# A change to a kernel

A Trainium2 kernel in raw Bass. Each change is traced through the code before it is run; then its result is given, and at the end why.

## The inputs

From the reference program:

~~~python
kernel_name = 'mk_seq_postln_d1_jaxref_r4_c802eb'
_drawn_inputs = setup_inputs
def setup_inputs(seed: int=0):
    np.random.seed(seed)
    _w = jnp.asarray
    def _L0_attn_setup():
        import jax, jax.numpy as jnp
        import numpy as np
        import math
        D_MODEL = 512
        NUM_HEADS = 16
        HEAD_DIM = D_MODEL // NUM_HEADS
        key = jax.random.key(seed)
        k_x, k_wqkv, k_bqkv, k_wo, k_bo = jax.random.split(key, 5)
        B, S = (2, 512)
        scale = 1.0 / math.sqrt(D_MODEL)
        return {'x': jax.random.normal(k_x, (B, S, D_MODEL), dtype=jnp.float32), 'w_qkv': jax.random.normal(k_wqkv, (3 * D_MODEL, D_MODEL), dtype=jnp.float32) * scale, 'b_qkv': jax.random.normal(k_bqkv, (3 * D_MODEL,), dtype=jnp.float32) * 0.01, 'w_out': jax.random.normal(k_wo, (D_MODEL, D_MODEL), dtype=jnp.float32) * scale, 'b_out': jax.random.normal(k_bo, (D_MODEL,), dtype=jnp.float32) * 0.01}
    _L0_attn_in = _L0_attn_setup()
    def _L0_ffn_setup():
        import jax, jax.numpy as jnp
        import numpy as np
        @jax.custom_vjp
        def ste_sign(x):
            return jnp.sign(x)
        def _ste_fwd(x):
            return (jnp.sign(x), None)
        def _ste_bwd(_, g):
            return (g,)
        ste_sign.defvjp(_ste_fwd, _ste_bwd)
        D_MODEL = 512
        D_HIDDEN = 2048
        key = jax.random.key(seed)
        k_x, k_up, k_dn = jax.random.split(key, 3)
        x = jax.random.normal(k_x, (2, 512, D_MODEL), dtype=jnp.float32)
        up_weight = jax.random.normal(k_up, (D_HIDDEN, D_MODEL), dtype=jnp.float32) * 0.02
        down_weight = jax.random.normal(k_dn, (D_MODEL, D_HIDDEN), dtype=jnp.float32) * 0.02
        up_scale = jnp.ones((D_HIDDEN,), dtype=jnp.float32)
        down_scale = jnp.ones((D_MODEL,), dtype=jnp.float32)
        output_scale = jnp.ones((1,), dtype=jnp.float32)
        return {'x': x, 'up_weight': up_weight, 'down_weight': down_weight, 'up_scale': up_scale, 'down_scale': down_scale, 'output_scale': output_scale}
    _L0_ffn_in = _L0_ffn_setup()
    _d = {'L0_attn_x': _L0_attn_in['x'], 'L0_attn_w_qkv': _L0_attn_in['w_qkv'], 'L0_attn_b_qkv': _L0_attn_in['b_qkv'], 'L0_attn_w_out': _L0_attn_in['w_out'], 'L0_attn_b_out': _L0_attn_in['b_out'], 'L0_ffn_up_weight': _L0_ffn_in['up_weight'], 'L0_ffn_down_weight': _L0_ffn_in['down_weight'], 'L0_ffn_up_scale': _L0_ffn_in['up_scale'], 'L0_ffn_down_scale': _L0_ffn_in['down_scale'], 'L0_ffn_output_scale': _L0_ffn_in['output_scale']}
    _x0 = _d['L0_attn_x']
    _d['L0_attn_x'] = jax.random.normal(jax.random.fold_in(jax.random.key(seed), 1), (2, 1024, 512), dtype=_x0.dtype)
    del _x0
    return _d
def setup_inputs(seed=0):
    import zlib
    import numpy as np
    out = dict(_drawn_inputs(seed))
    spreads = {'L0_ffn_up_scale': (1.0, 0.2), 'L0_ffn_down_scale': (1.0, 0.2)}
    factors = {'L0_attn_b_qkv': 6.112, 'L0_attn_b_out': 6.961}
    for name, (base, spread) in spreads.items():
        noise = np.random.default_rng([zlib.crc32(name.encode()), seed]).standard_normal(out[name].shape)
        drawn = base * np.exp(spread * noise) if base else spread * noise
        out[name] = jnp.asarray(drawn.astype(out[name].dtype))
    for name, factor in factors.items():
        out[name] = (out[name] * factor).astype(out[name].dtype)
    return out
~~~

## The kernel

This version passes the check below. Parts that the changes do not touch are left out, as marked.

~~~python
import numpy as np
import concourse.bass as bass
from concourse import mybir
from contextlib import ExitStack
FP32 = mybir.dt.float32
FP32R = mybir.dt.float32r
BF16 = mybir.dt.bfloat16
ALU = mybir.AluOpType
ACT = mybir.ActivationFunctionType
AXIS_X = mybir.AxisListType.X
P = 128
BATCH, SEQ, D, HEADS, FF = 2, 1024, 512, 16, 2048
HD = D // HEADS
TOKENS = BATCH * SEQ
DC = D // P
GROUPS = D // P
GH = P // HD
HALF = 512
NHALF = SEQ // HALF
QT = SEQ // P
STEPS = BATCH * GROUPS
SCALE = float(HD) ** -0.5
NEG = -3.0e38
EPS = 1e-5
PIECES = [(f, j, h) for f in range(NHALF) for j in range(4 * (f + 1)) for h in range(GH)]
NP = len(PIECES)
RING = 8
DIAG = [n for n, (f, j, h) in enumerate(PIECES) if j >= 4 * f]
ND = len(DIAG)
UNITS = [(h, i, c) for h in range(GH) for i in range(QT) for c in range(i // 4 + 1)]
NU = len(UNITS)
NC_ = 6
PROJ = [(0, 0), (1, 0), (0, 1), (1, 1), (2, 0), (2, 1)]
PARTS = [(0, 0), (1, 0), (0, 1)]
NJOBS = 9
CH = TOKENS // HALF
TT = HALF // P
HM = FF // P
class Multiples:
    def __init__(self, eng, i):
        self.eng, self.i, self.kept = eng, i, {}
    def __call__(self, k):
        if isinstance(self.i, int) or k == 1:
            return self.i * k
        if k not in self.kept:
            self.kept[k] = self.eng.snap(self.i * k)
        return self.kept[k]
class Step:
    def __init__(self, g, off):
        self.g, self.off, self.slot = g, off, off % 2
        self.batch, self.group = off % 2, g(1) + off // 2
        self.leading = isinstance(g(1), int) and g(1) == 0
    def count(self, per, more=0):
        return self.g(2 * per) + (self.off * per + more)
def wait(eng, sem, value):
    if not isinstance(value, int) or value > 0:
        eng.wait_ge(sem, value)
def piece_cols(n):
    f, j, _ = PIECES[n]
    lo = max(HALF * f, P * j)
    return lo, HALF * (f + 1) - lo, lo - HALF * f
def pv_slot(n):
    return n // GH * GH + (7 if PIECES[n][0] == 0 else 10)
SLOTS = pv_slot(NP - 1) + 1
def plan(attend, maxima, project, prep=0, lead=False):
    at = [[] for _ in range(SLOTS)]
    if attend:
        for n in range(NP):
            at[n].append(("score", n))
            at[pv_slot(n)].append(("pv", n))
        at[pv_slot(15)].append(("norm", 0))
        at[SLOTS - 1].append(("norm", 1))
    if maxima:
        at[0].append(("vturn", 0))
        at[3].append(("vturn", 1))
        first, last = (2, 43) if attend else (0, 30)
        for u in range(NU):
            at[first + u * (last - first) // NU].append(("max", u))
        at[last + 2].append(("shift", 0))
    if project:
        at[0].insert(0, ("load_w", 0))
        for c in range(DC):
            at[6 + c].append(("split_w", c))
        first, width = (12, 6.0) if attend else (10, 5.0)
        for k in range(NC_):
            for m in range(12):
                at[int(first + width * k + m * 0.38)].append(("proj", 12 * k + m))
            at[int(first + width * k + 11 * 0.38)].append(("spill", k))
        at[NP].append(("stack", 0))
    if lead:
        for n in range(2 * DC):
            at[12 + 4 * n].append(("second_x", n))
    if prep:
        for k in (range(0, 4) if prep == 1 else range(4, NJOBS)):
            s = 8 * k + 8 if prep == 1 else 8 * (k - 4)
            at[s].append(("job", k))
            for q in range(4):
                at[s + 6 + 2 * q].append(("sign", 4 * k + q))
    return [x for slot in at for x in slot]
def build(nc, x_rows, x_cols, w_qkv, b_qkv, w_out, b_out, up_w, down_w, up_s, down_s, out_s, out):
    top = ExitStack()
    with top:
        def sem(name):
            return top.enter_context(nc.semaphore(name))
        def sb(ctx, name, shape, dt, side=None):
            return ctx.enter_context(nc.sbuf_tensor(name, shape, dt, side=side))
        def pb(ctx, name, shape):
            return ctx.enter_context(nc.psum_tensor(name, shape, FP32))
        heads_dram = nc.dram_tensor("heads_t", [GROUPS, P, TOKENS], FP32, kind="Internal").ap()
# ... lines 110 to 118 left out
        s_wl = sem("w_low_ready")
        s_proj = sem("projection_done")
        s_spill = sem("projection_copied")
        s_lo = sem("qk_low_ready")
        s_stack = [sem(f"stack_filled{h}") for h in range(GH)]
        s_vt = sem("v_turned")
        s_vc = sem("v_ready")
        s_unit = sem("unit_scores_ready")
        s_max = sem("unit_max_ready")
# ... lines 128 to 133 left out
        s_exp = sem("probs_ready")
        s_mask = sem("probs_masked")
        s_pv = sem("probs_used")
        s_rc = sem("row_sum_inverted")
        s_norm = sem("heads_normalized")
        s_st = [sem(f"heads_stored{f}") for f in range(NHALF)]
# ... lines 140 to 143 left out
        stack = sb(left, "stack", [P, 2, 2, GH, SEQ], FP32R)
        v_cols = sb(left, "v_cols", [P, 2, SEQ], FP32)
        v_rows = sb(left, "v_rows", [P, 2, QT, P], FP32)
        probs = sb(left, "probs", [P, RING, HALF], FP32)
        inv_sum = sb(left, "inv_sum", [P, HALF], FP32)
        heads_sb = sb(left, "heads_sb", [P, NHALF, HALF], FP32)
        causal = sb(left, "causal", [P, HALF], BF16)
        ident = sb(left, "ident", [P, P], FP32)
        ones = sb(left, "ones", [P, HD], FP32)
        maxes = sb(left, "maxes", [P, 2, GH * QT], FP32)
# ... lines 154 to 161 left out
        parts = sb(right, "parts", [P, 4, SEQ], FP32R, "right")
        qk_full = sb(right, "qk_full", [P, HALF], FP32, "right")
        pa = ExitStack()
        ps_proj = pb(pa, "ps_proj", [P, HALF])
        ps_turn = pb(pa, "ps_turn", [P, HALF])
        ps_unit = [pb(pa, f"ps_unit{i}", [P, HALF]) for i in range(2)]
        ps_score = [pb(pa, f"ps_score{i}", [P, HALF]) for i in range(2)]
        ps_heads = pb(pa, "ps_heads", [P, HALF])
        ps_sum = pb(pa, "ps_sum", [P, HALF])
        def proj_bank(st, k):
            return ps_heads if st.leading and k % 2 else ps_proj
        def raw_piece(b, n):
            f, c = n // DC, n % DC
            return c, b * SEQ + f * HALF, probs[:, n, :]
# ... lines 176 to 237 left out
        A_LOOP = GROUPS - 1
        def steps(eng, run):
            first, last = Multiples(eng, 0), Multiples(eng, A_LOOP)
            run(Step(first, -2), plan(False, False, True, lead=True))
            run(Step(first, -1), plan(False, True, True))
            with eng.Fori(0, A_LOOP) as i:
                g = Multiples(eng, i)
                run(Step(g, 0), plan(True, True, True))
                run(Step(g, 1), plan(True, True, True))
            run(Step(last, 0), plan(True, True, False, 1))
            run(Step(last, 1), plan(True, False, False, 2))
        def wait_apart(eng, sem, value):
            wait(eng, sem, value)
            if not isinstance(value, int):
                eng.sem_inc(s_passed, 1)
# ... lines 253 to 267 left out
        LEAD = [("fetch", 0)] + [(w, i) for i in range(TT) for w in ("attn", "ln1")] + [("turn", i) for i in range(TT)]
        def chunks(eng, run):
            run(Multiples(eng, -1), LEAD)
            with eng.Fori(0, CH - 1) as i:
                run(Multiples(eng, i), chunk_plan(True))
            run(Multiples(eng, CH - 1), chunk_plan(False))
        @block.sync
        def _(sp):
            def load_x(b, n):
                c, t0, dst = raw_piece(b, n)
                if b == 1:
                    wait(sp, s_xh, n + 1)
                    wait(sp, s_xl, n + 1)
                sp.dma_start(dst, x_cols[c * P:(c + 1) * P, t0:t0 + HALF]).then_inc(s_x[n], 16)
            for s in s_st + s_os:
                sp.sem_inc(s, 16)
# ... lines 284 to 291 left out
            def run(st, todo):
                mx, pr = Step(st.g, st.off + 1), Step(st.g, st.off + 2)
                for what, n in todo:
                    if what == "load_w" and st.slot == 0 and not (st.leading and st.off == -2):
                        grp = pr.group
                        wait_apart(sp, s_wl, pr.count(DC // 2))
                        sp.dma_start(w_raw[:, :, :, :],
                                     w_qkv[bass.ds(grp, 1)].rearrange("a p c t e -> (a p) c t e")).then_inc(s_wd, 16)
                    if what == "stack":
                        wait_apart(sp, s_spill, pr.count(NC_, 4))
                        wait_apart(sp, s_lo, pr.count(4, 4))
                        if not st.leading:
                            wait_apart(sp, s_score, st.count(NP, NP))
                        for h in range(GH):
                            rows = slice(h * HD, (h + 1) * HD)
                            for quad, pair in enumerate((slice(0, 3, 2), slice(1, 3), slice(0, 4, 3))):
                                sp.dma_start(stack[quad * HD:(quad + 1) * HD, pr.slot, :, h, :].bitcast(FP32),
                                             parts[rows, pair, :].bitcast(FP32)).then_inc(s_stack[h], 16)
                    if what == "shift":
                        wait_apart(sp, s_mh, mx.count(1, 1))
                        wait(sp, s_ml, mx.count(1, 1))
                        for r, part in ((96, shift_h), (97, shift_l)):
                            sp.dma_start(stack[r:r + 1, mx.slot, 1, :, :].rearrange("a h (i q) -> a (h i) q", q=P)
                                         .bitcast(FP32), part[:, :].bitcast(FP32)).then_inc(s_md, 16)
                    if what == "norm":
                        wait_apart(sp, s_norm, st.count(NHALF, n + 2))
                        t0 = st.batch * SEQ + n * HALF
                        sp.dma_start(heads_dram[bass.ds(st.group, 1), :, t0:t0 + HALF].rearrange("a p t -> (a p) t"),
                                     heads_sb[:, n, :]).then_inc(s_st[n], 16)
                    if what == "job":
                        if n == 0:
                            wait(sp, s_proj, NC_ * STEPS)
                            for h in range(GH):
                                wait(sp, s_stack[h], 3 * 16 * STEPS)
                        wait(sp, s_sign, 4 * (n - 1))
                        if n == 2:
                            wait(sp, s_wol, 1)
                        src = w_out if n == 0 else (up_w if n < 5 else down_w)[(n - 1) % 4]
                        sp.dma_start(raw[:, n % 2, :], src).then_inc(s_raw[n % 2], 16)
            steps(sp, run)
            sp.wait_ge(s_norm, NHALF * STEPS + 1)
            for f in range(NHALF):
                sp.wait_ge(s_st[f], 16 * STEPS + 16)
            sp.dma_start(b_out_sb[:, :], b_out.partition_broadcast(P)).then_inc(s_c2, 16)
            sp.dma_start(gain[:, :], down_s.partition_broadcast(P)).then_inc(s_c2, 16)
            sp.dma_start(gain_one[:, :], out_s.partition_broadcast(P)).then_inc(s_c2, 16)
            sp.dma_start(up_scale[:, :], up_s).then_inc(s_c2, 16)
            def run2(t, todo):
                def nt(k):
                    return t(k) + k
# ... lines 342 to 357 left out
        def _(pool):
            nc.gpsimd.memset(ident[:, :], 0.0).then_inc(s_const, 1)
            nc.gpsimd.memset(causal[:, :], 0.0).then_inc(s_const, 1)
            nc.gpsimd.memset(ones[:, :], 1.0).then_inc(s_const, 1)
            nc.gpsimd.memset(maxes[:, :, :], NEG).then_inc(s_const, 1)
            pool.wait_ge(s_const, 4)
            nc.gpsimd.memset(stack[96:98, :, 0, :, :].bitcast(FP32), 1.0).then_inc(s_const, 1)
            pool.wait_ge(s_const, 5)
            nc.gpsimd.affine_select(out=ident[:, :], in_=ident[:, :], compare_op=ALU.not_equal, fill=1.0, base=0,
                                    pattern=[[-1, P]], channel_multiplier=1).then_inc(s_const, 1)
            nc.gpsimd.affine_select(out=causal[:, HALF - P:], in_=causal[:, HALF - P:], compare_op=ALU.is_ge, fill=NEG,
                                    base=0, pattern=[[-1, P]], channel_multiplier=1).then_inc(s_const, 1)
            def run(st, todo):
                pr = Step(st.g, st.off + 2)
                diag = 0
                for what, n in todo:
                    if what == "split_w" and st.slot == 0:
                        pool.wait_ge(s_wh, pr.group + 1)
                        nc.gpsimd.tensor_tensor(ws[1][:, n, :, :], w_raw[:, n, :, :], ws[0][:, n, :, :].bitcast(FP32),
                                                ALU.subtract).then_inc(s_wl, 1)
                    if what == "second_x":
                        c, t0, src = raw_piece(1, n)
                        pool.wait_ge(s_xh, 2 * DC + n + 1)
                        nc.gpsimd.tensor_tensor(xs[1][:, c, t0:t0 + HALF], src,
                                                xs[0][:, c, t0:t0 + HALF].bitcast(FP32),
                                                ALU.subtract).then_inc(s_xlp, 1)
                    if what == "spill" and n < 4:
                        t, f = PROJ[n]
                        wait(pool, s_spill, pr.count(NC_, n + 1))
                        nc.gpsimd.tensor_tensor(parts[:, 3 - 2 * t, f * HALF:(f + 1) * HALF], qk_full[:, :],
                                                parts[:, 2 - 2 * t, f * HALF:(f + 1) * HALF].bitcast(FP32),
                                                ALU.subtract).then_inc(s_lo, 1)
                    if what == "score" and n in DIAG:
                        wait_apart(pool, s_exp, st.count(NP, n + 1))
                        tile = probs[:, n % RING, 0:P]
                        nc.gpsimd.affine_select(out=tile, in_=tile, compare_op=ALU.is_ge, fill=0.0, base=0,
                                                pattern=[[1, P]], channel_multiplier=-1).then_inc(s_mask, 1)
                    if what == "sign" and n == 3:
                        wait(pool, s_sign, 4)
                        nc.gpsimd.tensor_tensor(wo[1][:, :, :], raw[:, 0, :].rearrange("p (c e) -> p c e", c=DC),
                                                wo[0][:, :, :].bitcast(FP32), ALU.subtract).then_inc(s_wol, 1)
            steps(pool, run)
            pool.wait_ge(s_norm, NHALF * STEPS + 1)
            nc.gpsimd.memset(ident2[:, :], 0.0).then_inc(s_c3, 1)
            nc.gpsimd.memset(eps[:, :], EPS).then_inc(s_c3, 1)
            pool.wait_ge(s_c3, 2)
            nc.gpsimd.affine_select(out=ident2[:, :], in_=ident2[:, :], compare_op=ALU.not_equal, fill=1.0, base=0,
                                    pattern=[[-1, P]], channel_multiplier=1).then_inc(s_c3, 1)
            pool.wait_ge(s_c2, 64)
            def run2(t, todo):
                def nt(k):
                    return t(k) + k
                for what, n in todo:
                    if what == "fetch":
                        for i in range(TT):
                            pool.wait_ge(s_xt[i], nt(16) + 16)
                            nc.gpsimd.tensor_tensor(x_tile[:, i, :], x_tile[:, i, :], b_out_sb[:, :],
                                                    ALU.add).then_inc(s_xb, 1)
                    if what == "up":
                        pool.wait_ge(s_hdh, t(HM) + n + 1)
                        if n >= 3:
                            pool.wait_ge(s_dn, t(HM) + n - 2)
                        nc.gpsimd.tensor_tensor(hid[1][:, n % 3, :], hid_raw[:, n % 2, :],
                                                hid[0][:, n % 3, :].bitcast(FP32), ALU.subtract).then_inc(s_hdl, 1)
            chunks(pool, run2)
        @block.scalar
        def _(act):
            def x_high(b, n):
                c, t0, src = raw_piece(b, n)
                act.wait_ge(s_x[n], 16 * (b + 1))
                nc.scalar.activation(xs[0][:, c, t0:t0 + HALF], src, ACT.Copy).then_inc(s_xh, 1)
            for n in range(8):
                x_high(0, n)
            act.wait_ge(s_bias, 16)
            def run(st, todo):
                mx, pr = Step(st.g, st.off + 1), Step(st.g, st.off + 2)
                if st.leading and st.off == -1:
                    act.wait_ge(s_xlp, 8)
                for what, n in todo:
                    if what == "second_x":
                        x_high(1, n)
                    if what == "spill":
                        t, f = PROJ[n]
                        bank = proj_bank(st, n)
                        bias = bias_g[:, pr.slot, t:t + 1]
                        act.wait_ge(s_proj, pr.count(NC_, n + 1))
                        if n == 0:
                            for h in range(GH):
                                wait(act, s_stack[h], pr.count(3 * 16))
                            nc.scalar.activation(bias_g[:, pr.slot, :],
                                                 bias_sb[:, bass.ds(pr.group, 1), :].rearrange("p a t -> p (a t)"),
                                                 ACT.Copy).then_inc(s_bias, 1)
                            act.wait_ge(s_bias, pr.count(1, 17))
                        if t < 2:
                            wait(act, s_lo, pr.count(4, n))
                            nc.scalar.activation(parts[:, 2 - 2 * t, f * HALF:(f + 1) * HALF], bank[:, :], ACT.Identity,
                                                 bias=bias)
                            nc.scalar.activation(qk_full[:, :], bank[:, :], ACT.Identity,
                                                 bias=bias).then_inc(s_spill, 1)
                        else:
                            wait(act, s_vt, pr.count(2, -2))
                            nc.scalar.activation(v_cols[:, pr.slot, f * HALF:(f + 1) * HALF], bank[:, :],
                                                 ACT.Identity, bias=bias).then_inc(s_spill, 1)
                    if what == "vturn":
                        act.wait_ge(s_vt, mx.count(2, n + 1))
                        nc.scalar.activation(v_rows[:, mx.slot, 4 * n:4 * n + 4, :],
                                             ps_turn[:, :].rearrange("p (j e) -> p j e", j=4),
                                             ACT.Copy).then_inc(s_vc, 1)
                    if what == "shift":
                        wait(act, s_md, mx.count(32))
                        act.wait_ge(s_mt, mx.count(1, 1))
                        nc.scalar.activation(shift_h[:, :], ps_turn[0:GH * QT, 0:P], ACT.Copy,
                                             scale=-1.0).then_inc(s_mh, 1)
                    if what == "score":
                        _, width, _ = piece_cols(n)
                        off = P if width == P else 0
                        act.wait_ge(s_score, st.count(NP, n + 1))
                        if n >= RING:
                            act.wait_ge(s_pv, st.count(NP, n - RING + 1))
                        nc.scalar.activation(probs[:, n % RING, 0:width], ps_score[n % 2][:, off:off + width],
                                             ACT.Exp, scale=SCALE).then_inc(s_exp, 1)
                    if what == "sign":
                        k, q = n // 4, n % 4
                        act.wait_ge(s_raw[k % 2], 16 * (k // 2 + 1))
                        src = raw[:, k % 2, q * HALF:(q + 1) * HALF]
                        if k == 0:
                            nc.scalar.activation(wo[0][:, q, :], src, ACT.Copy).then_inc(s_sign, 1)
                        elif k < 5:
                            nc.scalar.activation(up_sb[:, 4 * (k - 1) + q, :, :],
                                                 src.rearrange("p (c e) -> p c e", c=DC), ACT.Sign).then_inc(s_sign, 1)
                        else:
                            nc.scalar.activation(down_sb[:, 4 * (k - 5) + q, :], src, ACT.Sign).then_inc(s_sign, 1)
# ... lines 490 to 493 left out
                def nt(k):
                    return t(k) + k
# ... lines 496 to 525 left out
        def _(dve):
            for s in (s_norm, s_z, s_o):
                dve.sem_inc(s, 1)
            for n in range(8):
                c, t0, src = raw_piece(0, n)
                if n == 0:
                    dve.wait_ge(s_wd, 16)
                    nc.vector.tensor_copy(ws[0][:, :, :, :], w_raw[:, :, :, :]).then_inc(s_wh, 1)
                dve.wait_ge(s_xh, n + 1)
                nc.vector.tensor_tensor(xs[1][:, c, t0:t0 + HALF], src, xs[0][:, c, t0:t0 + HALF].bitcast(FP32),
                                        ALU.subtract).then_inc(s_xl, 1)
            dve.wait_ge(s_const, 7)
            def run(st, todo):
                mx, pr = Step(st.g, st.off + 1), Step(st.g, st.off + 2)
                for what, n in todo:
                    if what == "split_w" and n == 0 and st.slot == 0 and not (st.leading and st.off == -2):
                        dve.wait_ge(s_wd, pr.count(8, 16))
                        dve.wait_ge(s_proj, pr.count(NC_))
                        nc.vector.tensor_copy(ws[0][:, :, :, :], w_raw[:, :, :, :]).then_inc(s_wh, 1)
                    if what == "max":
                        h, i, c = UNITS[n]
                        col = h * QT + i
                        wait_apart(dve, s_unit, mx.count(NU, n + 1))
                        if c == i // 4:
                            width = P * (i % 4 + 1)
                            nc.vector.tensor_tensor_reduce(ps_unit[n % 2][:, 0:width], ps_unit[n % 2][:, 0:width],
                                                           causal[:, HALF - width:], 1.0, NEG, ALU.add, ALU.max,
                                                           maxes[:, 0, col:col + 1]).then_inc(s_max, 1)
                        else:
                            nc.vector.tensor_reduce(maxes[:, 1, col:col + 1], ps_unit[n % 2][:, :], AXIS_X,
                                                    ALU.max).then_inc(s_max, 1)
                    if what == "shift":
                        dve.wait_ge(s_max, mx.count(NU, NU))
                        wait(dve, s_mt, mx.count(1))
                        nc.vector.tensor_tensor(row_max[:, :], maxes[:, 0, :], maxes[:, 1, :], ALU.max).then_inc(s_mc, 1)
                        wait(dve, s_md, mx.count(32))
                        dve.wait_ge(s_mh, mx.count(1, 1))
                        nc.vector.scalar_tensor_tensor(out=shift_l[:, :], in0=ps_turn[0:GH * QT, 0:P], scalar=-1.0,
                                                       in1=shift_h[:, :].bitcast(FP32), op0=ALU.mult,
                                                       op1=ALU.subtract).then_inc(s_ml, 1)
                    if what == "norm":
                        dve.wait_ge(s_pv, st.count(NP, NP if n else 16))
                        nc.vector.reciprocal(inv_sum[:, :], ps_sum[:, :]).then_inc(s_rc, 1)
                        dve.wait_ge(s_rc, st.count(NHALF, n + 1))
                        dve.wait_ge(s_st[n], st.count(16, 16))
                        nc.vector.tensor_tensor(heads_sb[:, n, :], ps_heads[:, :], inv_sum[:, :],
                                                ALU.mult).then_inc(s_norm, 1)
            steps(dve, run)
            dve.wait_ge(s_c2, 64)
            dve.wait_ge(s_norm, NHALF * STEPS + 1)
            nc.vector.tensor_scalar(gain[:, :], gain[:, :], gain_one[:, 0:1], None, ALU.mult).then_inc(s_gain, 1)
            dve.wait_ge(s_gain, 1)
            def layer_norm(src, dst, k, steps_done, base, sq, sq_count, done):
                nc.vector.bn_stats(stats[:, k, :], src).then_inc(steps_done, 1)
                wait_apart(dve, steps_done, base + 1)
                nc.vector.bn_aggr(moments[:, k, :], stats[:, k, :]).then_inc(steps_done, 1)
                dve.wait_ge(sq, sq_count)
                nc.vector.reciprocal(rstd[:, k, :], std[:, k, :]).then_inc(steps_done, 1)
                dve.wait_ge(steps_done, base + 3)
                nc.vector.tensor_scalar(dst, src, moments[:, k, 0:1], rstd[:, k, :], ALU.subtract,
                                        ALU.mult).then_inc(done, 1)
            def run2(t, todo):
                def nt(k):
                    return t(k) + k
                for what, n in todo:
# ... lines 591 to 610 left out
                    if what == "up":
                        dve.wait_ge(s_hr, t(HM) + n + 1)
                        if n >= 3:
                            dve.wait_ge(s_dn, t(HM) + n - 2)
                        nc.vector.tensor_copy(hid[0][:, n % 3, :], hid_raw[:, n % 2, :]).then_inc(s_hdh, 1)
                    if what == "ln2":
                        if n == 0:
                            dve.wait_ge(s_dn, t(HM) + HM)
                        dve.wait_ge(s_o, t(TT) + n + 1)
                        nc.vector.tensor_tensor(z_sb[:, :], ps_down[n][:, :], gain[:, :], ALU.mult).then_inc(s_z, 1)
                        dve.wait_ge(s_z, t(2 * TT) + 2 * n + 2)
                        if n == 0:
                            dve.wait_ge(s_keep, t(1) + 1)
                        nc.vector.tensor_tensor(z_sb[:, :], z_sb[:, :], h1_keep[:, n, :], ALU.add).then_inc(s_z, 1)
                        dve.wait_ge(s_z, t(2 * TT) + 2 * n + 3)
                        dve.wait_ge(s_os[n % 2], t(32) + 16 * (n // 2) + 16)
# ... lines 627 to 630 left out
        def _(pe):
            pe.wait_ge(s_const, 7)
            def run(st, todo):
                mx, pr = Step(st.g, st.off + 1), Step(st.g, st.off + 2)
                diag = 0
                for what, n in todo:
                    if what == "proj":
                        k, m = n // 12, n % 12
# ... lines 639 to 645 left out
                        if st.leading and k in (0, 2):
                            sems = (s_xh, s_xl) if pr.batch == 0 else (s_xh, s_xlp)
                            if m < DC:
                                pe.wait_ge(s_xh, 8 * pr.batch + 4 * f + c + 1)
                            if m >= 2 * DC:
                                pe.wait_ge(sems[1], 4 * f + c + 1)
                        if m == 0 and k >= (2 if st.leading else 1):
                            pe.wait_ge(s_spill, pr.count(NC_, k - 1 if st.leading else k))
                        mm = nc.tensor.matmul(proj_bank(st, k)[:, :], ws[wp][:, c, t, :], xs[xp][:, c, t0:t0 + HALF],
                                              start=(m == 0), stop=(m == 11))
                        if m == 11:
                            mm.then_inc(s_proj, 1)
                    if what == "vturn":
                        pe.wait_ge(s_spill, mx.count(NC_, 5 + n))
                        if n == 0:
                            wait(pe, s_ml, mx.count(1))
                        else:
                            pe.wait_ge(s_vc, mx.count(2, 1))
                        for j in range(4):
                            mm = nc.tensor.transpose(ps_turn[:, j * P:(j + 1) * P],
# ... lines 666 to 668 left out
                    if what == "max":
                        h, i, c = UNITS[n]
                        width = P * (i % 4 + 1) if c == i // 4 else HALF
                        if n == 0 or UNITS[n - 1][0] != h:
                            pe.wait_ge(s_stack[h], mx.count(3 * 16, 3 * 16))
                        if n >= 2:
                            pe.wait_ge(s_max, mx.count(NU, n - 1))
                        nc.tensor.matmul(ps_unit[n % 2][:, 0:width], stack[0:96, mx.slot, 1, h, i * P:(i + 1) * P],
                                         stack[0:96, mx.slot, 0, h, c * HALF:c * HALF + width],
                                         start=True, stop=True).then_inc(s_unit, 1)
                    if what == "shift":
                        pe.wait_ge(s_mc, mx.count(1, 1))
                        pe.wait_ge(s_vc, mx.count(2, 2))
                        nc.tensor.transpose(ps_turn[0:GH * QT, 0:P], row_max[:, :], ident[:, :]).then_inc(s_mt, 1)
                    if what == "score":
                        f, j, h = PIECES[n]
                        lo, width, _ = piece_cols(n)
# ... lines 686 to 688 left out
                        if n >= 2:
                            pe.wait_ge(s_exp, st.count(NP, n - 1))
                        nc.tensor.matmul(ps_score[n % 2][:, 0:width + off],
                                         stack[0:98, st.slot, 0, h, j * P:(j + 1) * P],
                                         stack[0:98, st.slot, 1, h, lo - off:lo + width],
                                         start=True, stop=True).then_inc(s_score, 1)
                    if what == "pv":
                        f, j, h = PIECES[n]
                        _, width, at = piece_cols(n)
                        rows = slice(h * HD, (h + 1) * HD)
                        if j == 0 and h == 0:
                            pe.wait_ge(s_norm, st.count(NHALF, f + 1))
                        if n in DIAG:
                            diag += 1
                            pe.wait_ge(s_mask, st.count(ND, diag))
                        else:
                            pe.wait_ge(s_exp, st.count(NP, n + 1))
                        last = j == 4 * f + 3
                        nc.tensor.matmul(ps_heads[rows, at:at + width], v_rows[:, st.slot, j, rows],
                                         probs[:, n % RING, 0:width], start=(j == 0), stop=last,
                                         tile_position=(0, h * HD))
                        nc.tensor.matmul(ps_sum[rows, at:at + width], ones[:, :], probs[:, n % RING, 0:width],
                                         start=(j == 0), stop=last, tile_position=(0, h * HD)).then_inc(s_pv, 1)
            steps(pe, run)
            pe.wait_ge(s_sign, 4 * NJOBS)
            pe.wait_ge(s_wol, 1)
            pe.wait_ge(s_c3, 3)
            def run2(t, todo):
                def nt(k):
                    return t(k) + k
                for what, n in todo:
                    if what == "attn":
                        if n == 0:
                            pe.wait_ge(s_hlo, nt(1) + 1)
                        wait(pe, s_y, nt(TT) + n)
                        for m in range(3 * DC):
                            (wp, xp), c = PARTS[m // DC], m % DC
# ... lines 726 to 728 left out
                    if what == "turn":
                        pe.wait_ge(s_h1, nt(TT) + n + 1)
                        wait(pe, s_tl, nt(TT) + n)
                        for c in range(DC):
                            mm = nc.tensor.transpose(ps_turn2[:, c * P:(c + 1) * P], h1[:, n, c * P:(c + 1) * P],
# ... lines 734 to 755 left out
def kernel(L0_attn_x, L0_attn_w_qkv, L0_attn_b_qkv, L0_attn_w_out, L0_attn_b_out, L0_ffn_up_weight,
# ... lines 757 to 776 left out
    args = [nc.dram_tensor(name, a.shape, FP32, kind="ExternalInput").ap() for name, a in arrays.items()]
    out = nc.dram_tensor("out", (TOKENS, D), FP32, kind="ExternalOutput").ap()
# ... lines 779 to 782 left out
~~~

## The check

Each version is built for the chip and then run in the instruction-level simulator with its race detector on. The run must end, and the outputs must be finite and agree with the reference within bounds. A version can fail by a data race, a semaphore race, a deadlock, NaN or inf, wrong values, a read of memory that it has not written, or a refusal by the build. The simulator fills memory that was never written with NaN and refuses most reads of bytes that still belong to an earlier tile.

## Change 1, to the kernel above

~~~diff
--- before.py
+++ after.py
@@ -59,21 +59,24 @@
     f, j, _ = PIECES[n]
     lo = max(HALF * f, P * j)
     return lo, HALF * (f + 1) - lo, lo - HALF * f
-def pv_slot(n):
-    return n // GH * GH + (7 if PIECES[n][0] == 0 else 10)
-SLOTS = pv_slot(NP - 1) + 1
+PV_LAG = 6
+SLOTS = NP - GH + PV_LAG + 2
 def plan(attend, maxima, project, prep=0, lead=False):
     at = [[] for _ in range(SLOTS)]
     if attend:
         for n in range(NP):
             at[n].append(("score", n))
-            at[pv_slot(n)].append(("pv", n))
-        at[pv_slot(15)].append(("norm", 0))
-        at[SLOTS - 1].append(("norm", 1))
+        for g in range(NP // GH):
+            at[GH * g + PV_LAG].append(("pv", g))
+            at[GH * g + PV_LAG + 1].append(("sum", g))
+            f, j, _ = PIECES[GH * g]
+            if j == 4 * f + 3:
+                for q in range(4):
+                    at[min(GH * g + PV_LAG + 1 + q // 2, SLOTS - 1)].append(("norm", 4 * f + q))
     if maxima:
         at[0].append(("vturn", 0))
-        at[3].append(("vturn", 1))
-        first, last = (2, 43) if attend else (0, 30)
+        at[1].append(("vturn", 1))
+        first, last = (4, 42) if attend else (0, 30)
         for u in range(NU):
             at[first + u * (last - first) // NU].append(("max", u))
         at[last + 2].append(("shift", 0))
@@ -81,7 +84,7 @@
         at[0].insert(0, ("load_w", 0))
         for c in range(DC):
             at[6 + c].append(("split_w", c))
-        first, width = (12, 6.0) if attend else (10, 5.0)
+        first, width = (8, 5.7) if attend else (2 if maxima else 10, 5.0)
         for k in range(NC_):
             for m in range(12):
                 at[int(first + width * k + m * 0.38)].append(("proj", 12 * k + m))
@@ -119,6 +122,7 @@
         s_wl = sem("w_low_ready")
         s_proj = sem("projection_done")
         s_spill = sem("projection_copied")
+        s_qk = sem("qk_high_ready")
         s_lo = sem("qk_low_ready")
         s_stack = [sem(f"stack_filled{h}") for h in range(GH)]
         s_vt = sem("v_turned")
@@ -163,8 +167,8 @@
         qk_full = sb(right, "qk_full", [P, HALF], FP32, "right")
         pa = ExitStack()
         ps_proj = pb(pa, "ps_proj", [P, HALF])
-        ps_turn = pb(pa, "ps_turn", [P, HALF])
-        ps_unit = [pb(pa, f"ps_unit{i}", [P, HALF]) for i in range(2)]
+        ps_turn = ps_proj
+        ps_unit = [pb(pa, f"ps_unit{i}", [P, HALF]) for i in range(3)]
         ps_score = [pb(pa, f"ps_score{i}", [P, HALF]) for i in range(2)]
         ps_heads = pb(pa, "ps_heads", [P, HALF])
         ps_sum = pb(pa, "ps_sum", [P, HALF])
@@ -298,7 +302,7 @@
                         sp.dma_start(w_raw[:, :, :, :],
                                      w_qkv[bass.ds(grp, 1)].rearrange("a p c t e -> (a p) c t e")).then_inc(s_wd, 16)
                     if what == "stack":
-                        wait_apart(sp, s_spill, pr.count(NC_, 4))
+                        wait_apart(sp, s_qk, pr.count(4, 4))
                         wait_apart(sp, s_lo, pr.count(4, 4))
                         if not st.leading:
                             wait_apart(sp, s_score, st.count(NP, NP))
@@ -313,11 +317,12 @@
                         for r, part in ((96, shift_h), (97, shift_l)):
                             sp.dma_start(stack[r:r + 1, mx.slot, 1, :, :].rearrange("a h (i q) -> a (h i) q", q=P)
                                          .bitcast(FP32), part[:, :].bitcast(FP32)).then_inc(s_md, 16)
-                    if what == "norm":
-                        wait_apart(sp, s_norm, st.count(NHALF, n + 2))
-                        t0 = st.batch * SEQ + n * HALF
+                    if what == "norm" and n % 4 == 3:
+                        f = n // 4
+                        wait_apart(sp, s_norm, st.count(QT, n + 2))
+                        t0 = st.batch * SEQ + f * HALF
                         sp.dma_start(heads_dram[bass.ds(st.group, 1), :, t0:t0 + HALF].rearrange("a p t -> (a p) t"),
-                                     heads_sb[:, n, :]).then_inc(s_st[n], 16)
+                                     heads_sb[:, f, :]).then_inc(s_st[f], 16)
                     if what == "job":
                         if n == 0:
                             wait(sp, s_proj, NC_ * STEPS)
@@ -329,7 +334,7 @@
                         src = w_out if n == 0 else (up_w if n < 5 else down_w)[(n - 1) % 4]
                         sp.dma_start(raw[:, n % 2, :], src).then_inc(s_raw[n % 2], 16)
             steps(sp, run)
-            sp.wait_ge(s_norm, NHALF * STEPS + 1)
+            sp.wait_ge(s_norm, QT * STEPS + 1)
             for f in range(NHALF):
                 sp.wait_ge(s_st[f], 16 * STEPS + 16)
             sp.dma_start(b_out_sb[:, :], b_out.partition_broadcast(P)).then_inc(s_c2, 16)
@@ -369,7 +374,6 @@
                                     base=0, pattern=[[-1, P]], channel_multiplier=1).then_inc(s_const, 1)
             def run(st, todo):
                 pr = Step(st.g, st.off + 2)
-                diag = 0
                 for what, n in todo:
                     if what == "split_w" and st.slot == 0:
                         pool.wait_ge(s_wh, pr.group + 1)
@@ -383,7 +387,7 @@
                                                 ALU.subtract).then_inc(s_xlp, 1)
                     if what == "spill" and n < 4:
                         t, f = PROJ[n]
-                        wait(pool, s_spill, pr.count(NC_, n + 1))
+                        wait(pool, s_qk, pr.count(4, n + 1))
                         nc.gpsimd.tensor_tensor(parts[:, 3 - 2 * t, f * HALF:(f + 1) * HALF], qk_full[:, :],
                                                 parts[:, 2 - 2 * t, f * HALF:(f + 1) * HALF].bitcast(FP32),
                                                 ALU.subtract).then_inc(s_lo, 1)
@@ -397,7 +401,7 @@
                         nc.gpsimd.tensor_tensor(wo[1][:, :, :], raw[:, 0, :].rearrange("p (c e) -> p c e", c=DC),
                                                 wo[0][:, :, :].bitcast(FP32), ALU.subtract).then_inc(s_wol, 1)
             steps(pool, run)
-            pool.wait_ge(s_norm, NHALF * STEPS + 1)
+            pool.wait_ge(s_norm, QT * STEPS + 1)
             nc.gpsimd.memset(ident2[:, :], 0.0).then_inc(s_c3, 1)
             nc.gpsimd.memset(eps[:, :], EPS).then_inc(s_c3, 1)
             pool.wait_ge(s_c3, 2)
@@ -450,10 +454,11 @@
                             act.wait_ge(s_bias, pr.count(1, 17))
                         if t < 2:
                             wait(act, s_lo, pr.count(4, n))
-                            nc.scalar.activation(parts[:, 2 - 2 * t, f * HALF:(f + 1) * HALF], bank[:, :], ACT.Identity,
-                                                 bias=bias)
                             nc.scalar.activation(qk_full[:, :], bank[:, :], ACT.Identity,
                                                  bias=bias).then_inc(s_spill, 1)
+                            act.wait_ge(s_spill, pr.count(NC_, n + 1))
+                            nc.scalar.activation(parts[:, 2 - 2 * t, f * HALF:(f + 1) * HALF], qk_full[:, :],
+                                                 ACT.Copy).then_inc(s_qk, 1)
                         else:
                             wait(act, s_vt, pr.count(2, -2))
                             nc.scalar.activation(v_cols[:, pr.slot, f * HALF:(f + 1) * HALF], bank[:, :],
@@ -548,11 +553,11 @@
                         wait_apart(dve, s_unit, mx.count(NU, n + 1))
                         if c == i // 4:
                             width = P * (i % 4 + 1)
-                            nc.vector.tensor_tensor_reduce(ps_unit[n % 2][:, 0:width], ps_unit[n % 2][:, 0:width],
+                            nc.vector.tensor_tensor_reduce(ps_unit[n % 3][:, 0:width], ps_unit[n % 3][:, 0:width],
                                                            causal[:, HALF - width:], 1.0, NEG, ALU.add, ALU.max,
                                                            maxes[:, 0, col:col + 1]).then_inc(s_max, 1)
                         else:
-                            nc.vector.tensor_reduce(maxes[:, 1, col:col + 1], ps_unit[n % 2][:, :], AXIS_X,
+                            nc.vector.tensor_reduce(maxes[:, 1, col:col + 1], ps_unit[n % 3][:, :], AXIS_X,
                                                     ALU.max).then_inc(s_max, 1)
                     if what == "shift":
                         dve.wait_ge(s_max, mx.count(NU, NU))
@@ -564,15 +569,20 @@
                                                        in1=shift_h[:, :].bitcast(FP32), op0=ALU.mult,
                                                        op1=ALU.subtract).then_inc(s_ml, 1)
                     if what == "norm":
-                        dve.wait_ge(s_pv, st.count(NP, NP if n else 16))
-                        nc.vector.reciprocal(inv_sum[:, :], ps_sum[:, :]).then_inc(s_rc, 1)
-                        dve.wait_ge(s_rc, st.count(NHALF, n + 1))
-                        dve.wait_ge(s_st[n], st.count(16, 16))
-                        nc.vector.tensor_tensor(heads_sb[:, n, :], ps_heads[:, :], inv_sum[:, :],
+                        f, q = n // 4, n % 4
+                        cols = slice(q * P, (q + 1) * P)
+                        dve.wait_ge(s_pv, st.count(NP, NP if f else 4 * GH))
+                        if q == 0:
+                            dve.wait_ge(s_norm, st.count(QT, n + 1))
+                        nc.vector.reciprocal(inv_sum[:, cols], ps_sum[:, cols]).then_inc(s_rc, 1)
+                        dve.wait_ge(s_rc, st.count(QT, n + 1))
+                        if q == 0:
+                            dve.wait_ge(s_st[f], st.count(16, 16))
+                        nc.vector.tensor_tensor(heads_sb[:, f, cols], ps_heads[:, cols], inv_sum[:, cols],
                                                 ALU.mult).then_inc(s_norm, 1)
             steps(dve, run)
             dve.wait_ge(s_c2, 64)
-            dve.wait_ge(s_norm, NHALF * STEPS + 1)
+            dve.wait_ge(s_norm, QT * STEPS + 1)
             nc.vector.tensor_scalar(gain[:, :], gain[:, :], gain_one[:, 0:1], None, ALU.mult).then_inc(s_gain, 1)
             dve.wait_ge(s_gain, 1)
             def layer_norm(src, dst, k, steps_done, base, sq, sq_count, done):
@@ -632,7 +642,6 @@
             pe.wait_ge(s_const, 7)
             def run(st, todo):
                 mx, pr = Step(st.g, st.off + 1), Step(st.g, st.off + 2)
-                diag = 0
                 for what, n in todo:
                     if what == "proj":
                         k, m = n // 12, n % 12
@@ -649,6 +658,8 @@
                                 pe.wait_ge(s_xh, 8 * pr.batch + 4 * f + c + 1)
                             if m >= 2 * DC:
                                 pe.wait_ge(sems[1], 4 * f + c + 1)
+                        if n == 0 and not (st.leading and st.off == -2):
+                            pe.wait_ge(s_vc, mx.count(2, 2))
                         if m == 0 and k >= (2 if st.leading else 1):
                             pe.wait_ge(s_spill, pr.count(NC_, k - 1 if st.leading else k))
                         mm = nc.tensor.matmul(proj_bank(st, k)[:, :], ws[wp][:, c, t, :], xs[xp][:, c, t0:t0 + HALF],
@@ -671,14 +682,16 @@
                         width = P * (i % 4 + 1) if c == i // 4 else HALF
                         if n == 0 or UNITS[n - 1][0] != h:
                             pe.wait_ge(s_stack[h], mx.count(3 * 16, 3 * 16))
-                        if n >= 2:
-                            pe.wait_ge(s_max, mx.count(NU, n - 1))
-                        nc.tensor.matmul(ps_unit[n % 2][:, 0:width], stack[0:96, mx.slot, 1, h, i * P:(i + 1) * P],
+                        if n >= 3:
+                            pe.wait_ge(s_max, mx.count(NU, n - 2))
+                        nc.tensor.matmul(ps_unit[n % 3][:, 0:width], stack[0:96, mx.slot, 1, h, i * P:(i + 1) * P],
                                          stack[0:96, mx.slot, 0, h, c * HALF:c * HALF + width],
                                          start=True, stop=True).then_inc(s_unit, 1)
                     if what == "shift":
                         pe.wait_ge(s_mc, mx.count(1, 1))
                         pe.wait_ge(s_vc, mx.count(2, 2))
+                        if ("spill", NC_ - 1) in todo:
+                            pe.wait_ge(s_spill, pr.count(NC_, NC_))
                         nc.tensor.transpose(ps_turn[0:GH * QT, 0:P], row_max[:, :], ident[:, :]).then_inc(s_mt, 1)
                     if what == "score":
                         f, j, h = PIECES[n]
@@ -692,23 +705,25 @@
                                          stack[0:98, st.slot, 0, h, j * P:(j + 1) * P],
                                          stack[0:98, st.slot, 1, h, lo - off:lo + width],
                                          start=True, stop=True).then_inc(s_score, 1)
-                    if what == "pv":
-                        f, j, h = PIECES[n]
-                        _, width, at = piece_cols(n)
-                        rows = slice(h * HD, (h + 1) * HD)
-                        if j == 0 and h == 0:
-                            pe.wait_ge(s_norm, st.count(NHALF, f + 1))
-                        if n in DIAG:
-                            diag += 1
-                            pe.wait_ge(s_mask, st.count(ND, diag))
-                        else:
-                            pe.wait_ge(s_exp, st.count(NP, n + 1))
-                        last = j == 4 * f + 3
-                        nc.tensor.matmul(ps_heads[rows, at:at + width], v_rows[:, st.slot, j, rows],
-                                         probs[:, n % RING, 0:width], start=(j == 0), stop=last,
-                                         tile_position=(0, h * HD))
-                        nc.tensor.matmul(ps_sum[rows, at:at + width], ones[:, :], probs[:, n % RING, 0:width],
-                                         start=(j == 0), stop=last, tile_position=(0, h * HD)).then_inc(s_pv, 1)
+                    if what in ("pv", "sum"):
+                        f, j, _ = PIECES[GH * n]
+                        _, width, at = piece_cols(GH * n)
+                        if what == "pv" and j == 0:
+                            pe.wait_ge(s_norm, st.count(QT, 4 * f + 1))
+                        for h in range(GH):
+                            k = GH * n + h
+                            rows = slice(h * HD, (h + 1) * HD)
+                            args = dict(start=(j == 0), stop=(j == 4 * f + 3), tile_position=(0, h * HD))
+                            if what == "sum":
+                                nc.tensor.matmul(ps_sum[rows, at:at + width], ones[:, :], probs[:, k % RING, 0:width],
+                                                 **args).then_inc(s_pv, 1)
+                                continue
+                            if k in DIAG:
+                                pe.wait_ge(s_mask, st.count(ND, DIAG.index(k) + 1))
+                            else:
+                                pe.wait_ge(s_exp, st.count(NP, k + 1))
+                            nc.tensor.matmul(ps_heads[rows, at:at + width], v_rows[:, st.slot, j, rows],
+                                             probs[:, k % RING, 0:width], **args)
             steps(pe, run)
             pe.wait_ge(s_sign, 4 * NJOBS)
             pe.wait_ge(s_wol, 1)
~~~

### Trace

1. The hunks in order.
   - `plan`: `pv_slot` goes. `PV_LAG` is 6 and `SLOTS` is 48-4+8 = 52. "pv" and "sum" are per group of four pieces, "norm" is eight items, and vturn, max and proj slots move.
   - Semaphores: new `s_qk`.
   - PSUM: `ps_turn = ps_proj`, and three `ps_unit` banks.
   - SP: "stack" waits on `s_qk`. "norm" stores at n 3 and 7, and `s_norm` counts QT = 8 per step.
   - Pool: spill waits on `s_qk`, and the final `s_norm` wait is rescaled.
   - ACT: `qk_full` is written first, then `parts` from it.
   - DVE: maxima use bank n % 3, and norm works on 128-column quarters.
   - PE: proj and shift gain waits, maxima use bank n % 3, and pv and sum are split.

2. Plan by hand. NP = 48, NU = 48, ND = 32. pv g sits at 4g+6 and sum g at 4g+7, so g = 11 gives 50 and 51. Norms 0..3 fall at 19, 19, 20, 20. Norms 4..7 are clamped to 51, where they follow sum 11 in append order. With attend, maxima span 4..41 and shift is at 44. Proj runs from 8 to int(36.5+4.18) = 40 and stack is at 48. Second_x reaches 40 and sign reaches 44. No index passes 51.

3. PSUM space. proj, three units, two scores, heads and sum are eight banks of 2 KiB, which equals the eight banks per partition. It fits exactly.

4. Shared bank, step off -2 into -1. Can vturn 0 overwrite an unread projection? Leading steps put odd k in `ps_heads`, so the last user of `ps_proj` is k = 4. vturn 0 waits `s_spill, mx.count(NC_, 5 + n)` = 5, which is that spill. k = 5 sits in `ps_heads`, and vturn 1 waits 6 before proj 1 reuses that bank.

5. Shared bank inside step -1. vturns are at slots 0 and 1 and proj 0 is at slot 2. Proj 0 waits `s_vc, mx.count(2, 2)` = 2, so both ACT copies are finished. Shift at 32 follows proj 71 at 31. The new `s_spill, pr.count(NC_, NC_)` = 12 means every projection has been read.

6. Shared bank in the loop. At off 0, i = 0, k = 5 now uses `ps_proj`, and the following vturn 0 asks only for five spills. Is k = 5 exposed? PE's shift at slot 44 waited 18 = 6*3, so it had been read before. That same vturn 0 waits `s_ml, mx.count(1)`, whose increment is the DVE read of `ps_turn`. That DVE read itself waits for ACT's `s_mh`. Proj 0 is queued after vturn 0, so the shift data is safe as well. In the last maxima step `todo` holds no spill, but the previous shift covered the older ones. `s_vc` covers the copies there.

7. Unit banks. Unit n waits `s_max` n-2, the completion of unit n-3 on the same bank. Units 0..2 carry no `s_max` wait. The previous step's units 45..47 were finished when PE's shift passed `s_mc`, which DVE issues after `s_max` reaches NU. Both DVE branches read n % 3.

8. Spill order. ACT writes `qk_full`, increments `s_spill`, waits for its own value pr.count(6, n+1), then copies to `parts` and increments `s_qk`. For n = 0..3 these counts match the order of spills. Pool reads both buffers at `s_qk` n+1, which implies the earlier `qk_full` write. ACT's next write to `qk_full` waits `s_lo` n. `parts` is reused only after the `s_stack` waits at n = 0. SP's stack needs four `s_qk` and four `s_lo`, hence all of `parts`. Rounding to FP32R now happens in the Copy, from the same biased fp32 value, so the low part is still the remainder. The bank is free at `s_spill`, after its only read.

9. Probability ring of eight. Sum n carries `s_pv`, one per piece. The Trainium skill's tensor engine page says matmuls start and complete in program order, so sum of piece k implies pv of piece k. ACT score 8 needs `s_pv` 1 and score 11 needs 4, both from sum 0 at slot 7. Score 12 needs 5, from sum 1 at slot 11. Score 47 needs 40, from sum 9 at slot 43. From score 2 on, PE's score waits only look at `s_exp` n-1, so slots advance without a cycle.

10. pv and sum operands. Group n covers pieces 4n..4n+3, which share f and j, so width and `at` are common. `DIAG.index(k) + 1` equals the old running count. Starts at j = 0 span all 512 columns in each quadrant. The zero region on trn2 is bank by quadrant, as the PSUM page of the Trainium skill states, so the four heads do not clear one another.

11. Norm counts. `s_norm` starts at 1. pv with j = 0 waits 1 for f = 0 and 5 for f = 1, which is four quarters finished. Sum of that group is later on the same queue, so `ps_sum` is also safe. DVE's q = 0 wait of n+1 clears every earlier read of `inv_sum`. `s_rc` n+1 orders the reciprocal before the multiply. SP waits n+2 = 5 and 9, each after its whole half. `s_st[f]` is waited at q = 0 before any quarter of that half is rewritten. The final waits are 8*8+1 = 65, matching eight steps.

12. Cycle search around slots 19 to 22. DVE's norm 0 needs sum 3, which PE issues at 19 before its max. pv 4 at 22 needs norm 3, which DVE reaches at slot 20 after slot 19's maxima, already issued. At slot 51 norms need only sum 11. No loop closes.

13. Earlier projections against `split_w`. Splits stay at 6..9 and proj 0 starts at 8. m = 4, the first use of `ws[1]`, falls at int(9.52) = 9, after score 9. Pool's last split follows the mask of score 9, needing `s_exp` 10; ACT's exp 9 needs `s_pv` 2, available from slot 7. A wait for `s_wl` at m = 4 is therefore met. PE's weight waits are in left-out lines; a full `s_wl` wait at m = 0, slot 8, would stop PE before score 9 and form a cycle. The printed lines do not show that placement. `s_wh` comes from DVE slot 6 with no later dependence.

14. v buffers. ACT's vturn copy into `v_rows[mx.slot]` follows `s_vt`, whose transposes are queued after the previous step's pv 11 and complete after it. `v_cols` reuse still waits `s_vt, pr.count(2, -2)`.

15. Weighing. No printed line gives a fault. The riskiest new access is the transposes' write into the bank shared with projections. It is closed by the `s_spill` waits of vturn and of the shift (`pe.wait_ge(s_spill, pr.count(NC_, NC_))`) in one direction and by vturn 0's `s_ml` wait and proj 0's `s_vc` wait in the other. The remaining doubt is the unseen weight wait, which would show as a deadlock. The forecast is a pass.

Verdict before the run: it passes the check (chance of passing: 83 in 100).

### Result

The version passed the check.

## Why change 1 passed

A near version deadlocked:

~~~text
DeadlockException: Deadlock detected!
simulate(): machine quiescent with 44 timeline(s) still parked — deadlock:
  core 0 I-105: parked on SemWait { wait: SyncWait { sync_type: semaphore, id: 131, ant_name: Some("shift_high_ready"), wait_mode: sem_ge_imm, wait_value: Some(1), wait_reg: None }, receive_overhead_ns: 0 }
  core 0 I-1523: parked on SemWait { wait: SyncWait { sync_type: semaphore, id: 130, ant_name: Some("row_max_turned"), wait_mode: sem_ge_imm, wait_value: Some(1), wait_reg: None }, receive_overhead_ns: 8 }
[cut]
~~~

From that version to this one:

~~~diff
--- before.py
+++ after.py
@@ -71,6 +71,7 @@
             at[GH * g + PV_LAG + 1].append(("sum", g))
             f, j, _ = PIECES[GH * g]
-            if j >= 4 * f:
-                at[GH * g + PV_LAG + 1].append(("norm", j))
+            if j == 4 * f + 3:
+                for q in range(4):
+                    at[min(GH * g + PV_LAG + 1 + q // 2, SLOTS - 1)].append(("norm", 4 * f + q))
     if maxima:
         at[0].append(("vturn", 0))
@@ -84,5 +85,5 @@
         for c in range(DC):
             at[6 + c].append(("split_w", c))
-        first, width = (8, 5.9) if attend else (10, 5.0)
+        first, width = (8, 5.7) if attend else (2 if maxima else 10, 5.0)
         for k in range(NC_):
             for m in range(12):
@@ -571,5 +572,5 @@
                         f, q = n // 4, n % 4
                         cols = slice(q * P, (q + 1) * P)
-                        dve.wait_ge(s_pv, st.count(NP, GH * (n + 1) + (4 * GH if f else 0)))
+                        dve.wait_ge(s_pv, st.count(NP, NP if f else 4 * GH))
                         if q == 0:
                             dve.wait_ge(s_norm, st.count(QT, n + 1))
~~~

The easiest place to break is step off -1, where `ps_turn = ps_proj` makes PE's shift wait `s_spill, pr.count(NC_, NC_)` = 12. PE issues in program order, so it must already have issued all six projections of that step. The line `first, width = (8, 5.7) if attend else (2 if maxima else 10, 5.0)` ensures it. The last projection is at int(2 + 25 + 4.18) = 31, its spill is listed at 31 too, and shift is at 30 + 2 = 32.

The near version had first = 10 there. At slot 32 only projections 0..3 were complete (the fourth ends at 29), so `s_spill` could reach 6 + 4 = 10. Projection 5 would end at 39, behind the wait: PE waited for its own later matmuls. The row-maximum transpose was never issued. The message shows a wait for `row_max_turned` 1, likely ACT's `s_mt` wait, and for `shift_high_ready` 1, likely on `s_mh`. Value 1 is the first maxima step, off -1, which holds no pv or norm items.

With attend the order holds on both sides: 5.9 puts the last projection at 41, 5.7 at 40, and shift is at 44. The deciding rule comes from the code: a wait must not stand ahead, on one queue, of the work that satisfies it. The message agrees.

On a chip. No chip run of this version is shown, and a pass in the simulator leaves that open.

The trace in hindsight. The forecast was right. Step 5 decided it: proj 71 at slot 31 comes before shift at 32, so the wait for 12 spills can be met. Step 6 covers the same shared bank in the loop. Step 13 left one doubt, a weight wait in left-out lines that could have formed a cycle before score 9; the pass settles that no such deadlock occurs in the simulator. Steps 4 to 6 never asked what the old start of 10 would do; the near version shows it deadlocks.

To carry over. When two uses are merged into one PSUM bank and a wait is added for the other use's last copy, compute for every kind of step, prologue included, whether the work feeding that wait is listed earlier on the same queue.
